# A change to a kernel

A Trainium2 kernel in raw Bass. Each change is traced through the code before it is run; then its result is given, and at the end why.

## The inputs

From the reference program:

~~~python
kernel_name = 'mk_gnn_resnorm_d4_gnn_r64_2af222'
~~~

The reference program's inputs, by name, type and shape:

~~~text
x: float32 [100000, 128]
src: int32 [25000]
dst: int32 [25000]
edge_type_8: int32 [25000]
L0_gnn_W: float32 [3, 128, 128]
L0_gnn_att_src: float32 [3, 4, 32]
L0_gnn_att_dst: float32 [3, 4, 32]
L0_gnn_bias: float32 [3, 128]
L1_gnn_W: float32 [128, 256]
L1_gnn_b: float32 [128]
L2_gnn_weight: float32 [8, 128, 128]
L2_gnn_self_loop_weight: float32 [128, 128]
L2_gnn_bias: float32 [128]
L3_gnn_Wq: float32 [128, 128]
L3_gnn_bq: float32 [128]
L3_gnn_Wk: float32 [128, 128]
L3_gnn_bk: float32 [128]
L3_gnn_Wv: float32 [128, 128]
L3_gnn_bv: float32 [128]
L3_gnn_Wo: float32 [128, 128]
L3_gnn_bo: float32 [128]
~~~

## The kernel

This version passes the check below. Parts that the changes do not touch are left out, as marked.

~~~python
from contextlib import ExitStack
from itertools import chain
import numpy as np
import concourse.bass as bass
from concourse import mybir
F32 = mybir.dt.float32
BF16 = mybir.dt.bfloat16
I32 = mybir.dt.int32
ALU = mybir.AluOpType
ACT = mybir.ActivationFunctionType
AX = mybir.AxisListType
P = 128
D = 128
T = 4
ROWS = P * T
# ... lines 16 to 18 left out
RELS = 8
CHOICES = RELS - 1
AHEADS = 8
AD = D // AHEADS
LN_EPS = 1e-5
# ... lines 24 to 31 stand in the diff
B_SAGE, B_REL, B_Q, B_K, B_V, B_O = 5, 6, 7, 8, 9, 10
BIASES = 11
BW = D + HEADS
class Signal:
    def __init__(self, sems, counts, unit, per):
        self.sems, self.counts, self.unit, self.per = sems, counts, unit, per
    def __getitem__(self, k):
        return self.sems[k]
    def at(self, k, u, n=0):
        return (u * self.per + (n + 1)) * self.unit + self.counts[k]
    def before(self, k, u):
        return u * (self.per * self.unit) + self.counts[k]
class Signals:
    def __init__(self, nc, ctx):
        self.nc, self.ctx, self.free, self.lent, self.n = nc, ctx, {"step": [], "dma": [], "gather": []}, [], 0
        self.scopes = 0
    def make(self, strands=STRANDS, per=1, kind="step"):
        unit = 1 if kind == "step" else 16
        sems, counts = [], []
        for _ in range(strands):
            if self.free[kind]:
                sem, count = self.free[kind].pop(0)
            else:
                sem, count = self.ctx.enter_context(self.nc.semaphore(f"{kind}_{self.n}")), 0
                self.n += 1
            sems.append(sem)
            counts.append(count)
        signal = Signal(sems, counts, unit, per)
        self.lent.append((kind, signal))
        return signal
    def dma(self, strands=STRANDS, per=1):
        return self.make(strands, per, "dma")
    def gather(self, strands=STRANDS, per=1):
        return self.make(strands, per, "gather")
    @staticmethod
# ... lines 67 to 69 left out
    def buffers(self, ctx):
        self.scopes += 1
        tag = self.scopes
        return lambda name, shape, dt=F32: ctx.enter_context(self.nc.sbuf_tensor(f"{name}_{tag}", shape, dt))
# ... lines 74 to 76 left out
    def end(self, iterations):
        for kind, s in self.lent:
            for k, sem in enumerate(s.sems):
                n = iterations if isinstance(iterations, int) else iterations[k]
                self.free[kind].append((sem, s.counts[k] + n * s.per * s.unit))
        self.lent = []
def weights_setup(nc, a, w, ps, sig):
    sources = [
# ... lines 85 to 103 left out
    with nc.Block() as block:
        @block.sync
        def _(sp):
# ... lines 107 to 109 left out
            sp.wait_ge(loads[0], loads.at(0, 0, len(sources) - 1))
# ... lines 111 to 120 left out
        def _(pool):
            nc.gpsimd.memset(w.ident[:, :], 0.0).then_inc(cleared[0], 1)
# ... lines 123 to 133 left out
    transposed, masked, scores, scored, rows, hi, mid, mid32, lo, back = (sig.make(1) for _ in range(10))
    split_out, split_in = sig.dma(1, per=3), sig.dma(1)
    with nc.Block() as block:
# ... lines 137 to 152 left out
        def _(dve):
            dve.wait_ge(transposed[0], transposed.at(0, 0))
            nc.vector.tensor_copy(w.gat_t[:, :, :], ps[:, 0, 0:3 * D].rearrange("p (l o) -> p l o", o=D))
            for l in range(GAT_LAYERS):
                for s in range(2):
                    last = nc.vector.tensor_scalar(w.att_heads[:, l, 4 * s:4 * s + 4], w.head_mask[:, :],
                                                   w.att[:, l, s:s + 1], None, ALU.mult)
            last.then_inc(masked[0], 1)
            nc.vector.tensor_tensor(w.sage_own[:, :], ps[:, 1, 0:D], w.ident[:, :], ALU.add)
# ... lines 162 to 166 left out
            for l in (1, 2):
                last = nc.vector.tensor_tensor(w.brow[0:1, B_GAT_SHIFTED[l], 0:D],
                                               w.brow[0:1, B_GAT_SHIFTED[l], 0:D],
                                               ps[0:1, 3, l * D:(l + 1) * D], ALU.subtract)
            last.then_inc(rows[0], 1)
            dve.wait_ge(rows[0], rows.at(0, 0))
            nc.vector.tensor_copy(w.split[0:1, 0], w.brow[:, :, :]).then_inc(hi[0], 1)
            dve.wait_ge(hi[0], hi.at(0, 0))
            nc.vector.tensor_tensor(w.brow[:, :, :], w.brow[:, :, :], w.split[0:1, 0], ALU.subtract).then_inc(mid32[0], 1)
# ... lines 176 to 178 left out
            nc.vector.tensor_tensor(w.brow[:, :, :], w.brow[:, :, :], w.split[0:1, 1], ALU.subtract).then_inc(lo[0], 1)
            dve.wait_ge(lo[0], lo.at(0, 0))
            nc.vector.tensor_copy(w.split[0:1, 2], w.brow[:, :, :]).then_inc(back[0], 1)
            dve.wait_ge(scores[0], scores.at(0, 0))
            for l in range(GAT_LAYERS):
                nc.vector.tensor_copy(w.gat[:, l, D:BW], ps[:, 4, 8 * l:8 * l + 4])
# ... lines 185 to 188 left out
        def _(sp):
            sp.wait_ge(back[0], back.at(0, 0))
            for s in range(3):
                sp.dma_start(w.split_dram[s:s + 1], w.split[0:1, s]).then_inc(split_out[0], 16)
            sp.wait_ge(split_out[0], split_out.at(0, 0, 2))
            sp.dma_start(w.bias3[0:3, :, :], w.split_dram[0:3]).then_inc(split_in[0], 16)
            sp.wait_ge(split_in[0], split_in.at(0, 0))
# ... lines 196 to 229 stand in the diff
            for dst, src in sources:
                sp.dma_start(dst, src).then_inc(loaded[0], 16)
            sp.wait_ge(rowed[0], rowed.at(0, 0))
            for i in range(2):
# ... lines 234 to 275 stand in the diff
def layer_norm_scale(nc, pool, w, moments, scale, k, u, n, summed, powered, ready):
    pool.wait_ge(summed[k], summed.at(k, u, n))
    nc.gpsimd.tensor_tensor(scale[:, k, :], moments[:, k, :, 1], w.eps[:, :], ALU.add).then_inc(powered[k], 1)
# ... lines 279 to 512 stand in the diff
            done = self.nc.vector.tensor_scalar(self.V[:, k, 0, :], self.means(k), LN_EPS, None, ALU.add)
        else:
# ... lines 515 to 598 stand in the diff
    while at:
        head = min(at, key=lambda h: h[0])
        step = next(head[2], None)
        if step is None:
            at.remove(head)
        else:
            head[0] = step
class Edges:
    def __init__(self, n_nodes, n_edges):
        self.n_nodes, self.n_edges = n_nodes, n_edges
        self.chunks = -(-n_edges // (ROWS * STRANDS)) * STRANDS
        self.rounds = self.chunks // STRANDS
        self.tiles = self.chunks * T
        self.rows = self.tiles * P
        self.blocks = -(-self.tiles // P)
        self.padded = self.blocks * P
        self.score_blocks = -(-self.tiles * HEADS // P)
        self.score_tiles = self.score_blocks * P // HEADS
        self.block_rows = [min(P, self.tiles - b * P) for b in range(self.blocks)]
# ... lines 618 to 629 left out
def edge_setup(nc, a, w, e, ps, sig, sb, dense):
    NB, NTP, NT, NS, NTS = e.blocks, e.padded, e.tiles, e.score_blocks, e.score_tiles
# ... lines 632 to 647 left out
    for f, (name, skip) in enumerate((("src", 0), ("dst", 0), ("dst", 1), ("edge_type_8", 0))):
# ... lines 649 to 658 left out
    loaded, filled, padded, converted = sig.dma(1, per=len(srcs)), sig.dma(1, per=2 if e.n_nodes % P else 1), sig.make(1, per=2), sig.make(1)
    turned = sig.make(1)
    whole = e.n_nodes // P
    with nc.Block() as block:
# ... lines 663 to 670 left out
        def _(sp):
            sp.wait_ge(padded[0], padded.at(0, 0, 1))
            for dst, src in srcs:
                sp.dma_start(dst, src).then_inc(loaded[0], 16)
# ... lines 675 to 681 left out
        def _(dve):
            dve.wait_ge(loaded[0], loaded.at(0, 0, len(srcs) - 1))
            nc.vector.tensor_copy(idx_f[:, :, :, :], idx[:, :, :, :]).then_inc(converted[0], 1)
            dve.wait_ge(turned[0], turned.at(0, 0))
# ... lines 686 to 688 left out
        def _(pe):
# ... lines 690 to 693 left out
            last.then_inc(turned[0], 1)
# ... lines 695 to 699 left out
    with nc.Block() as block:
        @block.vector
        def _(dve):
            nc.vector.tensor_tensor(tmp[:, 0, :], col[:, 1, :], col[:, 2, :], ALU.is_equal).then_inc(ready[0], 1)
            dve.wait_ge(ready[0], ready.at(0, 0, 0))
            nc.vector.scalar_tensor_tensor(tmp[:, 1, :], tmp[:, 0, :], BIG, col[:, 1, :], ALU.mult,
                                           ALU.add).then_inc(ready[0], 1)
# ... lines 707 to 720 left out
        def _(sp):
# ... lines 722 to 728 left out
            for b in range(NB):
                rows = e.block_rows[b]
                for s in range(2):
                    sp.dma_start(w.masks_dram[s, b * P * P:b * P * P + rows * P].rearrange("(t e) -> t e", e=P),
                                 masks[0:rows, b, s, :]).then_inc(written[0], 16)
# ... lines 734 to 751 left out
    compared, cut = sig.make(1), sig.make(1)
# ... lines 753 to 816 left out
    sig.lent = held
    sig.end(1)
    step = sig.make(1, per=4)
    stored = sig.dma(1)
    with nc.Block() as block:
        @block.vector
        def _(dve):
# ... lines 824 to 827 left out
            nc.vector.scalar_tensor_tensor(p, p, float(e.rows), n, ALU.add, ALU.subtract).then_inc(step[0], 1)
            dve.wait_ge(step[0], step.at(0, 0, 1))
            nc.vector.tensor_tensor(p, p, q, ALU.mult).then_inc(step[0], 1)
            dve.wait_ge(step[0], step.at(0, 0, 2))
            nc.vector.tensor_tensor(ints[:, 0, 0:NT], p, n, ALU.add).then_inc(step[0], 1)
        @block.sync
        def _(sp):
            sp.wait_ge(step[0], step.at(0, 0, 3))
            sp.dma_start(w.lists_dram[3].rearrange("c p j -> p c j"),
                         ints[:, 0, 0:NT].rearrange("p (c j) -> p c j", j=T)).then_inc(stored[0], 16)
# ... lines 838 to 847 left out
class EdgeLine:
    def __init__(self):
        self.at = Steps("alone")
    def beside(self, eng, kind, n, steps=None, tail=0, norms=None):
        for u in iterations(eng, n, tail, head=2 if norms else 1):
            own = [] if steps is None else [steps(u)]
            if norms and not first(u):
                own.append(norms(u - 1))
            weave(*own)
        if norms:
            weave(norms(n - 1))
def ln_stats(nc, k, stats, src, tallied):
    for j in range(T):
        last = nc.vector.bn_stats(stats[:, k, j, :], src[:, j, :])
# ... lines 862 to 866 left out
        last = nc.vector.bn_aggr(b.moments[:, k, j, :], b.stats[:, k, j, :])
# ... lines 868 to 871 left out
        last = nc.vector.tensor_scalar(dst[:, j, :], src[:, j, :], b.moments[:, k, j, 0:1],
                                       b.scale[:, k, j:j + 1], ALU.subtract, ALU.mult)
    last.then_inc(normed[k], 1)
class Strands:
    def __init__(self, nc, sig, ctx, ps):
        sb = sig.buffers(ctx)
        K = STRANDS
        self.index = sb("chunk_index", [P, K, 2, T], I32)
        self.src = sb("chunk_src", [P, K, T, WIDE])
# ... lines 881 to 891 left out
        self.scale = sb("chunk_scale", [P, K, T])
        self.small = sb("chunk_small", [P, K, 3, T, 2 * HEADS])
        self.spare = sb("chunk_spare", [P, K])
        self.ps = ps
# ... lines 896 to 899 left out
    def tiles(self, bank):
        return bank.rearrange("p (j f) -> p j f", j=T)
def settle(eng, w):
    eng.sem_inc(w.settled, 1)
def turn(nc, w, dst, src, done):
    for j in range(T):
        last = nc.tensor.transpose(dst[:, j * P:(j + 1) * P], src[:, j, 0:D], w.ident[:, :])
    last.then_inc(done, 1)
# ... lines 908 to 910 left out
def gather(nc, rows, table, index, done):
# ... lines 912 to 914 left out
def gat_scores(nc, a, w, e, b, ps, sig, l, old, new):
# ... lines 916 to 919 left out
    rest_in, stored, kept = sig.dma(), sig.dma(), sig.dma(per=2)
    turned, own_turned, copied, own_copied, projected, scored, exped, lowered, elued = (
        sig.make() for _ in range(9))
# ... lines 923 to 969 left out
    with nc.Block() as block:
        @block.sync
        def _(sp):
# ... lines 973 to 1005 left out
            def store(sp, u):
# ... lines 1007 to 1124 left out
def gat_softmax(nc, w, e, ps, sig):
    NS, NTS, NT = e.score_blocks, e.score_tiles, e.tiles
    ctx = ExitStack()
    with ctx:
        sb = sig.buffers(ctx)
# ... lines 1130 to 1141 left out
        turned, back, exped = sig.make(1), sig.make(1), sig.make(1)
# ... lines 1143 to 1243 left out
        last = nc.vector.tensor_scalar(b.same[:, k, j * P:(j + 1) * P], b.same[:, k, j * P:(j + 1) * P],
                                       w.dst_chunk[:, c, j:j + 1], None, ALU.is_equal)
# ... lines 1246 to 1317 left out
def carry_sums(nc, w, e, ps, sig, width):
    NB = e.blocks
    ctx = ExitStack()
    with ctx:
        sb = sig.buffers(ctx)
        ends, outer = sb("end_sums", [P, 2, NB, WIDE]), sb("outer_sums", [P, 2, NB, WIDE])
        cleared, multiplied, copied = sig.make(1), sig.make(1), sig.make(1)
        ends_in, carried = sig.dma(1, per=2 * NB), sig.dma(1, per=2 * NB)
        with nc.Block() as block:
# ... lines 1327 to 1334 left out
            def _(sp):
                sp.wait_ge(cleared[0], cleared.at(0, 0))
                rows = w.ends_rows_dram.rearrange("s c a j f -> s (c a j) f")
# ... lines 1338 to 1364 left out
        last = nc.tensor.matmul(b.wide(k, width)[:, j], b.mask[:, k, j * P:(j + 1) * P], b.carry[:, k, j, 0:width],
                                start=True, stop=True)
    last.then_inc(done, 1)
def gat_finish(nc, w, e, b, sig, l, old, new):
# ... lines 1369 to 1371 left out
    own_in, carry_in, rest_in, stored = sig.dma(), sig.dma(per=2), sig.dma(), sig.dma()
    turned, copied, projected, carried, joined, looped, added, divided, exped, lowered, elued = (
        sig.make() for _ in range(11))
# ... lines 1375 to 1382 left out
    def load(sp, k, u, prev):
# ... lines 1384 to 1397 left out
    with nc.Block() as block:
        @block.sync
        def _(sp):
# ... lines 1401 to 1417 left out
            def store(sp, u):
# ... lines 1419 to 1542 left out
def dst_update(nc, a, w, e, b, ps, sig, kind, old, new, out):
# ... lines 1544 to 1546 left out
    own_in, carry_in, stored = sig.dma(), sig.dma(per=2), sig.gather(per=T) if kind == "att" else sig.dma()
    index_in = sig.dma() if kind == "att" else None
    turned, copied, projected, carried, joined, totalled, inverted, divided = (sig.make() for _ in range(8))
# ... lines 1550 to 1557 left out
    def load(sp, k, u, prev):
# ... lines 1559 to 1583 left out
    with nc.Block() as block:
# ... lines 1585 to 1696 left out
        def _(dve):
# ... lines 1698 to 1760 left out
            def norms(u):
                rows = [b.tiles(b.one(k)) if kind == "sage" else summed_rows[:, k] for k in K]
# ... lines 1763 to 1781 left out
    index_in, gathered, same_in, ends_out, stored = sig.dma(), sig.gather(per=T), sig.dma(), sig.dma(per=2), sig.dma()
    same, added, kept, turned, copied, projected = (sig.make() for _ in range(6))
# ... lines 1784 to 1917 left out
    index_in, gathered, same_in, ends_out, stored = sig.dma(), sig.gather(per=T), sig.dma(), sig.dma(per=2), sig.dma()
    same, added, kept, turned, copied, projected, summed = (sig.make() for _ in range(7))
# ... lines 1920 to 2098 left out
    same, added, kept, turned, copied, own_turned, own_copied = (sig.make() for _ in range(7))
    keyed, queried, query_kept, matched, reduced, clipped, bounded, exped, weighted = (sig.make() for _ in range(9))
# ... lines 2101 to 2290 left out
        return nc.dram_tensor(f"dram_{name}", shape, dt, kind="Internal").ap()
# ... lines 2292 to 2330 left out
        w.line.at = Steps(f"scores{l}")
# ... lines 2332 to 2336 left out
        w.line.at = Steps("sums")
# ... lines 2338 to 2342 left out
        w.line.at = Steps(f"finish{l}")
# ... lines 2344 to 2346 left out
    for kind, old, new in (("sage", t[1], t[2]), ("rel", t[2], t[1]), ("att", t[1], None)):
        w.line.at = Steps(f"{kind}_messages")
# ... lines 2349 to 2359 left out
        w.line.at = Steps("alone" if kind == "att" else f"{kind}_update")
# ... lines 2361 to 2366 left out
        def sb(name, shape, dt=F32):
            return ctx.enter_context(nc.sbuf_tensor(name, shape, dt))
        sig = Signals(nc, ctx)
        w = Weights()
        w.ctx = ctx
        w.ident = sb("identity", [P, P])
        w.ones_col = sb("ones_col", [P, 1])
        w.minus1 = sb("minus1", [P, 1])
        w.power, w.eps = sb("power", [P, T]), sb("eps", [P, T])
# ... lines 2376 to 2378 left out
        w.gat = sb("gat_weights", [P, GAT_LAYERS, BW])
        w.own_scores = sb("own_scores", [P, GAT_LAYERS, 2 * HEADS])
        w.sage_own, w.sage_mean = sb("sage_own", [P, D]), sb("sage_mean", [P, D])
        w.rel = sb("rel_weights", [P, RELS, D])
# ... lines 2383 to 2386 left out
        ps = ctx.enter_context(nc.psum_tensor("banks", [P, 8, ROWS], F32))
        with ExitStack() as tmp:
            def tb(name, shape, dt=F32):
                return tmp.enter_context(nc.sbuf_tensor(name, shape, dt))
# ... lines 2391 to 2399 left out
        w.line = EdgeLine()
# ... lines 2401 to 2413 left out
~~~

## The check

Each version is built for the chip and then run in the instruction-level simulator with its race detector on. The run must end, and the outputs must be finite and agree with the reference within bounds. A version can fail by a data race, a semaphore race, a deadlock, NaN or inf, wrong values, a read of memory that it has not written, or a refusal by the build. The simulator fills memory that was never written with NaN and refuses most reads of bytes that still belong to an earlier tile.

## Change 1, to the kernel above

~~~diff
--- before.py
+++ after.py
@@ -24,8 +24,7 @@
 GAT_LAYERS = 3
 WIDE = D + AHEADS
 FAR = 1e30
-LANES = 3
-GROUPS = 2
+LANES = 6
 STRANDS = 2
 B_GAT = (0, 1, 2)
 B_GAT_SHIFTED = (0, 3, 4)
@@ -196,34 +195,30 @@
             sp.wait_ge(scored[0], scored.at(0, 0))
     sig.end(1)
 def dense_room(nc, w):
-    tiles = GROUPS * T
     room = w.sums[:, :, :, :].rearrange("p c j f -> p (c j f)")
     w.room = room
-    at = 5 * LANES * GROUPS * ROWS
+    at = 5 * LANES * ROWS
     def take(partitions, size):
         nonlocal at
         at += size
         return room[0:partitions, at - size:at]
-    w.rootT = take(tiles, LANES * P).rearrange("p (k r) -> p k r", k=LANES)
-    w.picks = take(tiles, 3 * tiles * D).rearrange("p (i j f) -> p i j f", i=3, j=tiles)
-    w.gat_rows = take(1, GAT_LAYERS * D).rearrange("p (l f) -> p l f", f=D)
-    w.ones_row = take(1, ROWS)
+    w.rootT = take(P, LANES * P).rearrange("p (k r) -> p k r", k=LANES)
+    w.picks = take(P, 3 * T * D).rearrange("p (i j f) -> p i j f", i=3, j=T)
+    w.gat_bias = take(P, 2 * GAT_LAYERS)
     w.centre, w.sage_centred = take(P, D), take(P, D)
-    w.mean_col, w.power8 = take(P, 1), take(P, tiles)
+    w.mean_col, w.half = take(P, 1), take(P, T)
 def dense_weights(nc, a, w, ps, sig, tb):
-    tiles = GROUPS * T
-    cols = tb("bias_columns", [P, 2])
+    cols = tb("bias_columns", [P, GAT_LAYERS + 2])
     turned = tb("sage_turned", [P, D])
     centred = tb("centred_rows", [1, 2, D])
-    sources = [
-        (w.gat_rows[0:1, :, :], a["L0_gnn_bias"].rearrange("(a l) o -> a l o", a=1)),
-        (cols[:, 0:1], a["L1_gnn_b"].rearrange("(o a) -> o a", a=1)),
-        (cols[:, 1:2], a["L3_gnn_bo"].rearrange("(o a) -> o a", a=1)),
-    ]
+    sources = [(cols[:, l:l + 1], a["L0_gnn_bias"][l].rearrange("(o a) -> o a", a=1)) for l in range(GAT_LAYERS)]
+    sources += [(cols[:, GAT_LAYERS + i:GAT_LAYERS + i + 1], a[name].rearrange("(o a) -> o a", a=1))
+                for i, name in enumerate(("L1_gnn_b", "L3_gnn_bo"))]
     loaded = sig.dma(1, per=len(sources))
-    w.rows_dram = nc.dram_tensor("bias_rows_spread", [6, D], F32, kind="Internal").ap()
+    w.rows_dram = nc.dram_tensor("bias_rows_spread", [2, D], F32, kind="Internal").ap()
     cleared, centre_made, summed, rowed, half, half_kept, made, kept = (sig.make(1) for _ in range(8))
-    spread, picked = sig.dma(1, per=2), sig.dma(1, per=3 * tiles)
+    carried, total = sig.make(1, per=2), sig.make(1, per=3)
+    spread, picked = sig.dma(1, per=2), sig.dma(1, per=3 * T)
     with nc.Block() as block:
         @block.sync
         def _(sp):
@@ -234,42 +229,47 @@
                 sp.dma_start(w.rows_dram[i:i + 1, :], centred[0:1, i, :]).then_inc(spread[0], 16)
             sp.wait_ge(cleared[0], cleared.at(0, 0))
             sp.wait_ge(spread[0], spread.at(0, 0, 1))
-            for j in range(tiles):
+            for j in range(T):
                 for i, row in enumerate((w.rows_dram[0:1, :], a["L2_gnn_bias"].rearrange("(a o) -> a o", a=1),
                                          w.rows_dram[1:2, :])):
                     sp.dma_start(w.picks[j:j + 1, i, j, :], row).then_inc(picked[0], 16)
-            sp.wait_ge(picked[0], picked.at(0, 0, 3 * tiles - 1))
+            sp.wait_ge(picked[0], picked.at(0, 0, 3 * T - 1))
         @block.vector
         def _(dve):
             nc.vector.memset(w.picks[:, :, :, :], 0.0).then_inc(cleared[0], 1)
-            nc.vector.memset(w.power8[:, :], -0.5)
+            nc.vector.tensor_scalar(w.centre[:, :], w.ident[:, :], -1.0 / D, None, ALU.add).then_inc(centre_made[0], 1)
+            nc.vector.memset(w.rootT[:, :, :], 0.0)
+            nc.vector.memset(w.half[:, :], 0.5)
             nc.vector.memset(w.mean_col[:, :], 1.0 / D)
-            nc.vector.memset(w.ones_row[:, :], 1.0)
-            nc.vector.tensor_scalar(w.centre[:, :], w.ident[:, :], -1.0 / D, None, ALU.add).then_inc(centre_made[0], 1)
             dve.wait_ge(loaded[0], loaded.at(0, 0, len(sources) - 1))
+            nc.vector.tensor_copy(w.gat_bias[:, 0:1], cols[:, 0:1]).then_inc(total[0], 1)
             dve.wait_ge(summed[0], summed.at(0, 0))
-            nc.vector.tensor_scalar(w.gat_rows[0:1, 0, :], w.gat_rows[0:1, 0, :], 1.0, None, ALU.add)
-            for l in (1, 2):
-                nc.vector.scalar_tensor_tensor(w.gat_rows[0:1, l, :], w.gat_rows[0:1, l, :], 1.0,
-                                               ps[0:1, 0, l * D:(l + 1) * D], ALU.add, ALU.subtract)
             nc.vector.tensor_copy(centred[0:1, :, :], ps[0:1, 1, 0:2 * D].rearrange("p (i o) -> p i o", o=D)
                                   ).then_inc(rowed[0], 1)
             dve.wait_ge(half[0], half.at(0, 0))
             nc.vector.tensor_copy(turned[:, :], ps[:, 2, 0:D]).then_inc(half_kept[0], 1)
+            for l in (1, 2):
+                dve.wait_ge(carried[0], carried.at(0, 0, l - 1))
+                nc.vector.tensor_tensor(w.gat_bias[:, l:l + 1], ps[:, 3 + l, 0:1], cols[:, l:l + 1],
+                                        ALU.add).then_inc(total[0], 1)
+            dve.wait_ge(total[0], total.at(0, 0, 2))
+            nc.vector.tensor_scalar(w.gat_bias[:, 3:6], w.gat_bias[:, 0:3], 1.0, None, ALU.add)
             dve.wait_ge(made[0], made.at(0, 0))
             nc.vector.tensor_copy(w.sage_centred[:, :], ps[:, 3, 0:D]).then_inc(kept[0], 1)
             dve.wait_ge(kept[0], kept.at(0, 0))
         @block.tensor
         def _(pe):
-            for l in (1, 2):
-                nc.tensor.matmul(ps[0:1, 0, l * D:(l + 1) * D], w.ones_col[:, :], w.gat[:, l, 0:D], start=True, stop=True)
             pe.wait_ge(loaded[0], loaded.at(0, 0, len(sources) - 1))
             pe.wait_ge(centre_made[0], centre_made.at(0, 0))
             for i in range(2):
-                last = nc.tensor.matmul(ps[0:1, 1, i * D:(i + 1) * D], cols[:, i:i + 1], w.centre[:, :],
-                                        start=True, stop=True)
+                last = nc.tensor.matmul(ps[0:1, 1, i * D:(i + 1) * D], cols[:, GAT_LAYERS + i:GAT_LAYERS + i + 1],
+                                        w.centre[:, :], start=True, stop=True)
             last.then_inc(summed[0], 1)
             nc.tensor.matmul(ps[:, 2, 0:D], w.sage_own[:, :], w.centre[:, :], start=True, stop=True).then_inc(half[0], 1)
+            for l in (1, 2):
+                pe.wait_ge(total[0], total.at(0, 0, l - 1))
+                nc.tensor.matmul(ps[:, 3 + l, 0:1], w.gat[:, l, 0:D], w.gat_bias[:, l - 1:l], start=True,
+                                 stop=True).then_inc(carried[0], 1)
             pe.wait_ge(half_kept[0], half_kept.at(0, 0))
             nc.tensor.matmul(ps[:, 3, 0:D], turned[:, :], w.centre[:, :], start=True, stop=True).then_inc(made[0], 1)
     sig.end(1)
@@ -279,234 +279,226 @@
     pool.wait_ge(powered[k], powered.at(k, u, n))
     nc.gpsimd.tensor_tensor(scale[:, k, :], scale[:, k, :], w.power[:, :], ALU.pow).then_inc(ready[k], 1)
 class Span:
-    load = -9.0
-    turn, take = 0.0, 1.2
-    layer = (2.6, 6.2, 9.8)
-    exp = (3.7, 7.3, 10.9)
-    elu = (4.6, 8.2, 11.8)
-    join = 13.2
-    centre, square0 = 14.8, 15.4
-    sage, spread0, root0, flip0, flipped0, bias0 = 16.8, 18.7, 19.0, 19.6, 19.9, 20.2
-    square1, keep1 = 20.8, 20.9
-    rel, spread1, root1, flip1, flipped1, bias1 = 22.4, 24.3, 24.6, 25.2, 25.5, 25.8
-    relu = 26.5
-    centre2, square2 = 28.0, 28.6
-    spread2_turn, spread2, root2, flip2, flipped2, bias2 = 30.0, 31.0, 31.3, 31.9, 32.2, 32.5
-    keep3, square3 = 33.0, 34.4
-    back, spread3_turn, spread3, power = 34.6, 35.8, 36.7, 36.9
-    out, store = 38.7, 40.2
-    pace = 17.5
+    pace = 8.2
+    load = -14.0
+    turn, take = -4.6, 0.6
+    layer = (0.8, 5.7, 7.8)
+    exp = (4.5, 7.2, 12.4)
+    low = (3.9, 6.4, 11.9)
+    elu = (4.2, 7.1, 12.1)
+    join = 14.1
+    centre, square0, means0, sage = 15.2, 18.5, 16.4, 17.2
+    value0, root0, flip0, flipped0, bias0 = 18.6, 24.6, 21.3, 22.8, 22.0
+    keep1, square1, means1, rel = 22.2, 23.8, 23.5, 23.6
+    value1, root1, flip1, flipped1, bias1 = 25.4, 28.0, 26.1, 29.7, 29.1
+    relu = 29.6
+    centre2, square2, means2 = 30.6, 34.9, 31.9
+    value2, root2, flip2, flipped2, bias2 = 34.5, 36.5, 35.3, 39.2, 38.1
+    keep3, square3, back, means3 = 39.5, 39.8, 38.6, 39.6
+    value3, power, out, store = 39.8, 43.5, 44.1, 44.5
 class DenseLine:
     def __init__(self, nc, a, w, ps, sig, sb, out):
         self.nc, self.w = nc, w
         n_nodes = a["x"].shape[0]
         self.full = n_nodes // ROWS
         self.groups = -(-n_nodes // ROWS)
-        self.batches = -(-self.groups // GROUPS)
-        assert self.groups % GROUPS == 0 and self.groups == self.full + 1
+        assert self.groups == self.full + 1
         self.last_rows = slice(n_nodes - ROWS, n_nodes)
         self.repeated = (ROWS - (n_nodes - self.full * ROWS)) // T
         self.x, self.out = a["x"], out
         self.ps = ps
-        tiles = GROUPS * T
-        size = LANES * GROUPS * ROWS
+        size = LANES * ROWS
         self.X, self.XT, self.E, self.U, self.Y = (
-            w.room[:, n * size:(n + 1) * size].rearrange("p (k i r) -> p k i r", k=LANES, i=GROUPS) for n in range(5))
-        self.V, self.root = sb("line_v", [P, LANES, 4, tiles]), sb("line_root", [P, LANES, 2, tiles])
+            w.room[:, n * size:(n + 1) * size].rearrange("p (k r) -> p k r", k=LANES) for n in range(5))
+        self.V, self.root = sb("line_v", [P, LANES, 4, T]), sb("line_root", [P, LANES, T])
         self.rootT = w.rootT
-        def per(n):
+        def per(n=1):
             return sig.make(LANES, per=n)
-        self.loaded, self.stored = [sig.dma(LANES) for _ in range(GROUPS)], [sig.dma(LANES) for _ in range(GROUPS)]
-        self.turned, self.taken = per(GROUPS), per(GROUPS)
-        self.layered, self.exped, self.elued = per(3 * GROUPS), per(3 * GROUPS), per(3 * GROUPS)
-        self.joined, self.centred, self.squared = per(GROUPS), per(2 * GROUPS), per(4 * GROUPS)
-        self.spread, self.valued, self.logged, self.rooted = per(4), per(4), per(3), per(4)
-        self.flipped, self.flip_kept = per(3), per(3)
-        self.biased, self.kept1, self.relued, self.kept3 = per(3 * GROUPS), per(GROUPS), per(GROUPS), per(GROUPS)
-        self.backed, self.outed = per(GROUPS), per(GROUPS)
-        self.mean_before = self.in_turn((Span.sage, Span.rel, Span.spread2_turn, Span.spread3_turn))
+        self.loaded, self.stored = sig.dma(LANES), sig.dma(LANES)
+        self.turned, self.taken, self.joined = per(), per(), per()
+        self.layered, self.exped, self.lowered, self.elued = per(3), per(3), per(3), per(3)
+        self.centred, self.squared, self.spread, self.valued = per(2), per(4), per(4), per(4)
+        self.rooted, self.flipped, self.flip_kept, self.biased = per(4), per(3), per(3), per(3)
+        self.kept1, self.relued, self.kept3 = per(), per(), per()
+        self.backed, self.outed = per(), per()
+        self.mean_before = self.in_turn((Span.means0, Span.means1, Span.means2, Span.means3))
         self.flip_before = self.in_turn((Span.flip0, Span.flip1, Span.flip2))
     def in_turn(self, spans):
-        turns = sorted((b * Span.pace + span, b, n) for b in range(self.batches) for n, span in enumerate(spans))
+        turns = sorted((b * Span.pace + span, b, n) for b in range(self.groups) for n, span in enumerate(spans))
         turns = [(b % LANES, b // LANES, n) for _, b, n in turns]
         return dict(zip(turns[1:], turns))
     def rows(self, table, g):
         rows = table[self.last_rows, :] if g == self.full else table[g * ROWS:(g + 1) * ROWS, :]
         return rows.rearrange("(p j) f -> p (j f)", j=T)
-    def bank(self, k, i):
-        return self.ps[:, GROUPS * k + i, :]
+    def bank(self, k):
+        return self.ps[:, k, :]
     def means(self, k):
-        return self.ps[:, GROUPS * LANES, GROUPS * T * k:GROUPS * T * k + GROUPS * T]
+        return self.ps[:, LANES, T * k:T * k + T]
     def roots(self, k):
-        return self.ps[0:GROUPS * T, GROUPS * LANES + 1, P * k:P * k + P]
+        return self.ps[0:T, LANES + 1, P * (k % T):P * (k % T) + P]
     @staticmethod
     def tile(j):
         return slice(j * D, (j + 1) * D)
+    @staticmethod
+    def tiles(ap):
+        return ap.rearrange("p (j f) -> p j f", j=T)
     def sync(self, sp, b):
         k, u = b % LANES, b // LANES
         t = b * Span.pace
         yield t + Span.load
-        for i in range(GROUPS):
-            if u:
-                sp.wait_ge(self.turned[k], self.turned.at(k, u - 1, i))
-            sp.dma_start(self.X[:, k, i, :], self.rows(self.x, b * GROUPS + i)).then_inc(self.loaded[i][k], 16)
+        if u:
+            sp.wait_ge(self.turned[k], self.turned.at(k, u - 1))
+        sp.dma_start(self.X[:, k, :], self.rows(self.x, b)).then_inc(self.loaded[k], 16)
         yield t + Span.store
-        for i in range(GROUPS):
-            g = b * GROUPS + i
-            skip = self.repeated if g == self.full else 0
-            sp.wait_ge(self.outed[k], self.outed.at(k, u, i))
-            sp.dma_start(self.rows(self.out, g)[skip:P, :], self.Y[skip:P, k, i, :]).then_inc(self.stored[i][k], 16)
+        skip = self.repeated if b == self.full else 0
+        sp.wait_ge(self.outed[k], self.outed.at(k, u))
+        sp.dma_start(self.rows(self.out, b)[skip:P, :], self.Y[skip:P, k, :]).then_inc(self.stored[k], 16)
     def sync_end(self, sp):
         for k in range(LANES):
-            u = (self.batches - 1 - k) // LANES
-            for i in range(GROUPS):
-                sp.wait_ge(self.stored[i][k], self.stored[i].at(k, u))
+            sp.wait_ge(self.stored[k], self.stored.at(k, (self.groups - 1 - k) // LANES))
     def tensor_means(self, pe, k, u, n):
+        pe.wait_ge(self.squared[k], self.squared.at(k, u, n))
         if (k, u, n) in self.mean_before:
             lane, round_, which = self.mean_before[k, u, n]
             pe.wait_ge(self.valued[lane], self.valued.at(lane, round_, which))
-        for i in range(GROUPS):
-            pe.wait_ge(self.squared[k], self.squared.at(k, u, n * GROUPS + i))
-            for j in range(T):
-                last = self.nc.tensor.matmul(self.means(k)[:, i * T + j:i * T + j + 1], self.E[:, k, i, self.tile(j)],
-                                             self.w.mean_col[:, :], start=True, stop=True)
+        for j in range(T):
+            last = self.nc.tensor.matmul(self.means(k)[:, j:j + 1], self.E[:, k, self.tile(j)],
+                                         self.w.mean_col[:, :], start=True, stop=True)
         last.then_inc(self.spread[k], 1)
     def tensor_flip(self, pe, k, u, n):
+        pe.wait_ge(self.rooted[k], self.rooted.at(k, u, n))
         if (k, u, n) in self.flip_before:
             lane, round_, which = self.flip_before[k, u, n]
             pe.wait_ge(self.flip_kept[lane], self.flip_kept.at(lane, round_, which))
-        pe.wait_ge(self.rooted[k], self.rooted.at(k, u, n))
-        self.nc.tensor.transpose(self.roots(k), self.root[:, k, 1, :], self.w.ident[:, :]).then_inc(self.flipped[k], 1)
+        self.nc.tensor.transpose(self.roots(k), self.root[:, k, :], self.w.ident[:, :]).then_inc(self.flipped[k], 1)
     def tensor_bias(self, pe, k, u, n):
         pe.wait_ge(self.flip_kept[k], self.flip_kept.at(k, u, n))
-        for i in range(GROUPS):
-            for j in range(T):
-                last = self.nc.tensor.matmul(self.bank(k, i)[:, self.tile(j)], self.w.picks[:, n, i * T + j, :],
-                                             self.rootT[:, k, :], start=False, stop=j == T - 1,
-                                             skip_group_check=n == 2)
-            last.then_inc(self.biased[k], 1)
+        for j in range(T):
+            last = self.nc.tensor.matmul(self.bank(k)[:, self.tile(j)], self.w.picks[:, n, j, :], self.rootT[:, k, :],
+                                         start=False, stop=j == T - 1, skip_group_check=n == 2)
+        last.then_inc(self.biased[k], 1)
     def tensor(self, pe, b):
         nc, w = self.nc, self.w
         k, u = b % LANES, b // LANES
         t = b * Span.pace
-        G = range(GROUPS)
+        def turn():
+            pe.wait_ge(self.loaded[k], self.loaded.at(k, u))
+            if u:
+                pe.wait_ge(self.outed[k], self.outed.at(k, u - 1))
+            for j in range(T):
+                last = nc.tensor.transpose(self.bank(k)[:, self.tile(j)], self.X[:, k, self.tile(j)], w.ident[:, :])
+            last.then_inc(self.turned[k], 1)
+        def layer(l):
+            if l == 0:
+                pe.wait_ge(self.taken[k], self.taken.at(k, u))
+            else:
+                pe.wait_ge(self.elued[k], self.elued.at(k, u, l - 1))
+            nc.tensor.matmul(self.bank(k), w.gat[:, l, 0:D], (self.XT if l == 0 else self.E)[:, k, :],
+                             start=True, stop=True).then_inc(self.layered[k], 1)
+        def centre():
+            pe.wait_ge(self.joined[k], self.joined.at(k, u))
+            nc.tensor.matmul(self.bank(k), w.centre[:, :], self.XT[:, k, :], start=True,
+                             stop=True).then_inc(self.centred[k], 1)
+        def sage():
+            pe.wait_ge(self.squared[k], self.squared.at(k, u, 0))
+            nc.tensor.matmul(self.bank(k), w.sage_centred[:, :], self.XT[:, k, :], start=True, stop=False)
+        def rel():
+            pe.wait_ge(self.kept1[k], self.kept1.at(k, u))
+            nc.tensor.matmul(self.bank(k), w.self_loop[:, :], self.U[:, k, :], start=True, stop=False)
+        def centre2():
+            pe.wait_ge(self.relued[k], self.relued.at(k, u))
+            nc.tensor.matmul(self.bank(k), w.centre[:, :], self.XT[:, k, :], start=True,
+                             stop=True).then_inc(self.centred[k], 1)
+        def back():
+            pe.wait_ge(self.kept3[k], self.kept3.at(k, u))
+            for j in range(T):
+                last = nc.tensor.transpose(self.bank(k)[:, self.tile(j)], self.U[:, k, self.tile(j)], w.ident[:, :])
+            last.then_inc(self.backed[k], 1)
         yield t + Span.turn
-        for i in G:
-            pe.wait_ge(self.loaded[i][k], self.loaded[i].at(k, u))
-            if u:
-                pe.wait_ge(self.outed[k], self.outed.at(k, u - 1, i))
-            for j in range(T):
-                last = nc.tensor.transpose(self.bank(k, i)[:, self.tile(j)], self.X[:, k, i, self.tile(j)], w.ident[:, :])
-            last.then_inc(self.turned[k], 1)
+        turn()
         for l in range(GAT_LAYERS):
             yield t + Span.layer[l]
-            for i in G:
-                if l == 0:
-                    pe.wait_ge(self.taken[k], self.taken.at(k, u, i))
-                else:
-                    pe.wait_ge(self.elued[k], self.elued.at(k, u, (l - 1) * GROUPS + i))
-                nc.tensor.matmul(self.bank(k, i), w.gat_rows[0:1, l, :], w.ones_row[0:1, :], start=True, stop=False)
-                nc.tensor.matmul(self.bank(k, i), w.gat[:, l, 0:D], (self.XT if l == 0 else self.E)[:, k, i, :],
-                                 start=False, stop=True).then_inc(self.layered[k], 1)
+            layer(l)
         yield t + Span.centre
-        for i in G:
-            pe.wait_ge(self.joined[k], self.joined.at(k, u, i))
-            nc.tensor.matmul(self.bank(k, i), w.centre[:, :], self.XT[:, k, i, :], start=True,
-                             stop=True).then_inc(self.centred[k], 1)
+        centre()
+        yield t + Span.means0
+        self.tensor_means(pe, k, u, 0)
         yield t + Span.sage
-        for i in G:
-            pe.wait_ge(self.squared[k], self.squared.at(k, u, i))
-            nc.tensor.matmul(self.bank(k, i), w.sage_centred[:, :], self.XT[:, k, i, :], start=True, stop=False)
-        self.tensor_means(pe, k, u, 0)
+        sage()
         yield t + Span.flip0
         self.tensor_flip(pe, k, u, 0)
         yield t + Span.bias0
         self.tensor_bias(pe, k, u, 0)
         yield t + Span.rel
-        for i in G:
-            pe.wait_ge(self.kept1[k], self.kept1.at(k, u, i))
-            nc.tensor.matmul(self.bank(k, i), w.self_loop[:, :], self.U[:, k, i, :], start=True, stop=False)
+        rel()
+        yield t + Span.means1
         self.tensor_means(pe, k, u, 1)
         yield t + Span.flip1
         self.tensor_flip(pe, k, u, 1)
         yield t + Span.bias1
         self.tensor_bias(pe, k, u, 1)
         yield t + Span.centre2
-        for i in G:
-            pe.wait_ge(self.relued[k], self.relued.at(k, u, i))
-            nc.tensor.matmul(self.bank(k, i), w.centre[:, :], self.XT[:, k, i, :], start=True,
-                             stop=True).then_inc(self.centred[k], 1)
-        yield t + Span.spread2_turn
+        centre2()
+        yield t + Span.means2
         self.tensor_means(pe, k, u, 2)
         yield t + Span.flip2
         self.tensor_flip(pe, k, u, 2)
         yield t + Span.bias2
         self.tensor_bias(pe, k, u, 2)
         yield t + Span.back
-        for i in G:
-            pe.wait_ge(self.kept3[k], self.kept3.at(k, u, i))
-            for j in range(T):
-                last = nc.tensor.transpose(self.bank(k, i)[:, self.tile(j)], self.U[:, k, i, self.tile(j)], w.ident[:, :])
-            last.then_inc(self.backed[k], 1)
-        yield t + Span.spread3_turn
+        back()
+        yield t + Span.means3
         self.tensor_means(pe, k, u, 3)
-    def scalar_square(self, act, k, i, src):
-        self.nc.scalar.activation(self.E[:, k, i, :], src, ACT.Square).then_inc(self.squared[k], 1)
-    def scalar_root(self, act, k, u, n):
-        act.wait_ge(self.valued[k], self.valued.at(k, u, n))
-        self.nc.scalar.activation(self.root[:, k, 0, :], self.V[:, k, n, :], ACT.Ln).then_inc(self.logged[k], 1)
-        act.wait_ge(self.logged[k], self.logged.at(k, u, n))
-        self.nc.scalar.activation(self.root[:, k, 1, :], self.root[:, k, 0, :], ACT.Exp, scale=0.5
-                                  ).then_inc(self.rooted[k], 1)
+    def scalar_flipped(self, act, k, u, n):
+        act.wait_ge(self.flipped[k], self.flipped.at(k, u, n))
+        self.nc.scalar.activation(self.rootT[0:T, k, :], self.roots(k), ACT.Copy).then_inc(self.flip_kept[k], 1)
     def scalar(self, act, b):
         nc, w = self.nc, self.w
         k, u = b % LANES, b // LANES
         t = b * Span.pace
-        G = range(GROUPS)
+        def square(src):
+            nc.scalar.activation(self.E[:, k, :], src, ACT.Square).then_inc(self.squared[k], 1)
         yield t + Span.take
-        for i in G:
-            act.wait_ge(self.turned[k], self.turned.at(k, u, i))
-            nc.scalar.activation(self.XT[:, k, i, :], self.bank(k, i), ACT.Copy).then_inc(self.taken[k], 1)
+        act.wait_ge(self.turned[k], self.turned.at(k, u))
+        nc.scalar.activation(self.XT[:, k, :], self.bank(k), ACT.Copy).then_inc(self.taken[k], 1)
         for l in range(GAT_LAYERS):
             yield t + Span.exp[l]
-            for i in G:
-                act.wait_ge(self.layered[k], self.layered.at(k, u, l * GROUPS + i))
-                nc.scalar.activation(self.E[:, k, i, :], self.bank(k, i), ACT.Exp,
-                                     bias=w.minus1[:, :]).then_inc(self.exped[k], 1)
+            act.wait_ge(self.layered[k], self.layered.at(k, u, l))
+            nc.scalar.activation(self.E[:, k, :], self.bank(k), ACT.Exp,
+                                 bias=w.gat_bias[:, l:l + 1]).then_inc(self.exped[k], 1)
         yield t + Span.square0
-        for i in G:
-            act.wait_ge(self.centred[k], self.centred.at(k, u, i))
-            self.scalar_square(act, k, i, self.bank(k, i))
-        yield t + Span.root0
-        self.scalar_root(act, k, u, 0)
+        act.wait_ge(self.centred[k], self.centred.at(k, u, 0))
+        square(self.bank(k))
+        yield t + Span.flipped0
+        self.scalar_flipped(act, k, u, 0)
         yield t + Span.square1
-        for i in G:
-            act.wait_ge(self.kept1[k], self.kept1.at(k, u, i))
-            act.wait_ge(self.spread[k], self.spread.at(k, u, 0))
-            self.scalar_square(act, k, i, self.U[:, k, i, :])
-        yield t + Span.root1
-        self.scalar_root(act, k, u, 1)
+        act.wait_ge(self.kept1[k], self.kept1.at(k, u))
+        act.wait_ge(self.spread[k], self.spread.at(k, u, 0))
+        square(self.U[:, k, :])
+        yield t + Span.flipped1
+        self.scalar_flipped(act, k, u, 1)
         yield t + Span.square2
-        for i in G:
-            act.wait_ge(self.centred[k], self.centred.at(k, u, GROUPS + i))
-            self.scalar_square(act, k, i, self.bank(k, i))
-        yield t + Span.root2
-        self.scalar_root(act, k, u, 2)
+        act.wait_ge(self.centred[k], self.centred.at(k, u, 1))
+        act.wait_ge(self.spread[k], self.spread.at(k, u, 1))
+        square(self.bank(k))
+        yield t + Span.flipped2
+        self.scalar_flipped(act, k, u, 2)
         yield t + Span.keep3
-        for i in G:
-            act.wait_ge(self.biased[k], self.biased.at(k, u, 2 * GROUPS + i))
-            nc.scalar.activation(self.U[:, k, i, :], self.bank(k, i), ACT.Copy).then_inc(self.kept3[k], 1)
+        act.wait_ge(self.biased[k], self.biased.at(k, u, 2))
+        nc.scalar.activation(self.U[:, k, :], self.bank(k), ACT.Copy).then_inc(self.kept3[k], 1)
         yield t + Span.square3
-        for i in G:
-            act.wait_ge(self.kept3[k], self.kept3.at(k, u, i))
-            act.wait_ge(self.spread[k], self.spread.at(k, u, 2))
-            self.scalar_square(act, k, i, self.U[:, k, i, :])
+        act.wait_ge(self.kept3[k], self.kept3.at(k, u))
+        act.wait_ge(self.spread[k], self.spread.at(k, u, 2))
+        square(self.U[:, k, :])
     def gpsimd(self, pool, b):
         k, u = b % LANES, b // LANES
-        yield b * Span.pace + Span.power
-        pool.wait_ge(self.valued[k], self.valued.at(k, u, 3))
-        self.nc.gpsimd.tensor_tensor(self.root[:, k, 0, :], self.V[:, k, 3, :], self.w.power8[:, :],
-                                     ALU.pow).then_inc(self.rooted[k], 1)
+        for n, span in enumerate((Span.root0, Span.root1, Span.root2, Span.power)):
+            yield b * Span.pace + span
+            pool.wait_ge(self.valued[k], self.valued.at(k, u, n))
+            if n:
+                pool.wait_ge(self.flipped[k], self.flipped.at(k, u, n - 1))
+            self.nc.gpsimd.tensor_tensor(self.root[:, k, :], self.V[:, k, n, :], (self.w.half if n < 3 else self.w.power)[:, :],
+                                         ALU.pow).then_inc(self.rooted[k], 1)
     def vector_value(self, dve, k, u, n):
         dve.wait_ge(self.spread[k], self.spread.at(k, u, n))
         if n == 0:
@@ -515,84 +507,69 @@
             done = self.nc.vector.scalar_tensor_tensor(self.V[:, k, n, :], self.V[:, k, n - 1, :], LN_EPS,
                                                        self.means(k), ALU.mult, ALU.add)
         done.then_inc(self.valued[k], 1)
-    def vector_flipped(self, dve, k, u, n):
-        dve.wait_ge(self.flipped[k], self.flipped.at(k, u, n))
-        self.nc.vector.tensor_copy(self.rootT[:, k, :], self.roots(k)).then_inc(self.flip_kept[k], 1)
     def vector(self, dve, b):
-        nc = self.nc
+        nc, w = self.nc, self.w
         k, u = b % LANES, b // LANES
         t = b * Span.pace
-        G = range(GROUPS)
         for l in range(GAT_LAYERS):
+            yield t + Span.low[l]
+            dve.wait_ge(self.exped[k], self.exped.at(k, u, l))
+            nc.vector.tensor_scalar(self.E[:, k, :], self.E[:, k, :], 1.0, w.gat_bias[:, 3 + l:4 + l], ALU.min,
+                                    ALU.subtract).then_inc(self.lowered[k], 1)
             yield t + Span.elu[l]
-            for i in G:
-                dve.wait_ge(self.exped[k], self.exped.at(k, u, l * GROUPS + i))
-                nc.vector.scalar_tensor_tensor(self.E[:, k, i, :], self.E[:, k, i, :], 1.0, self.bank(k, i), ALU.min,
-                                               ALU.max).then_inc(self.elued[k], 1)
+            dve.wait_ge(self.lowered[k], self.lowered.at(k, u, l))
+            nc.vector.tensor_tensor(self.E[:, k, :], self.E[:, k, :], self.bank(k), ALU.max).then_inc(self.elued[k], 1)
         yield t + Span.join
-        for i in G:
-            dve.wait_ge(self.elued[k], self.elued.at(k, u, 2 * GROUPS + i))
-            nc.vector.tensor_tensor(self.XT[:, k, i, :], self.XT[:, k, i, :], self.E[:, k, i, :],
-                                    ALU.add).then_inc(self.joined[k], 1)
-        yield t + Span.spread0
+        dve.wait_ge(self.elued[k], self.elued.at(k, u, 2))
+        nc.vector.scalar_tensor_tensor(self.XT[:, k, :], self.XT[:, k, :], w.gat_bias[:, 2:3], self.E[:, k, :], ALU.add,
+                                       ALU.add).then_inc(self.joined[k], 1)
+        yield t + Span.value0
         self.vector_value(dve, k, u, 0)
-        yield t + Span.flipped0
-        self.vector_flipped(dve, k, u, 0)
         yield t + Span.keep1
-        for i in G:
-            dve.wait_ge(self.biased[k], self.biased.at(k, u, i))
-            nc.vector.tensor_copy(self.U[:, k, i, :], self.bank(k, i)).then_inc(self.kept1[k], 1)
-        yield t + Span.spread1
+        dve.wait_ge(self.biased[k], self.biased.at(k, u, 0))
+        nc.vector.tensor_copy(self.U[:, k, :], self.bank(k)).then_inc(self.kept1[k], 1)
+        yield t + Span.value1
         self.vector_value(dve, k, u, 1)
-        yield t + Span.flipped1
-        self.vector_flipped(dve, k, u, 1)
         yield t + Span.relu
-        for i in G:
-            dve.wait_ge(self.biased[k], self.biased.at(k, u, GROUPS + i))
-            nc.vector.scalar_tensor_tensor(self.XT[:, k, i, :], self.bank(k, i), 0.0, self.U[:, k, i, :], ALU.max,
-                                           ALU.add).then_inc(self.relued[k], 1)
-        yield t + Span.spread2
+        dve.wait_ge(self.biased[k], self.biased.at(k, u, 1))
+        nc.vector.scalar_tensor_tensor(self.XT[:, k, :], self.bank(k), 0.0, self.U[:, k, :], ALU.max,
+                                       ALU.add).then_inc(self.relued[k], 1)
+        yield t + Span.value2
         self.vector_value(dve, k, u, 2)
-        yield t + Span.flipped2
-        self.vector_flipped(dve, k, u, 2)
-        yield t + Span.spread3
+        yield t + Span.value3
         self.vector_value(dve, k, u, 3)
         yield t + Span.out
-        for i in G:
-            dve.wait_ge(self.backed[k], self.backed.at(k, u, i))
-            dve.wait_ge(self.rooted[k], self.rooted.at(k, u, 3))
-            if u:
-                dve.wait_ge(self.stored[i][k], self.stored[i].at(k, u - 1))
-            nc.vector.tensor_tensor(self.Y[:, k, i, :].rearrange("p (j f) -> p j f", j=T),
-                                    self.bank(k, i).rearrange("p (j f) -> p j f", j=T),
-                                    self.root[:, k, 0, i * T:(i + 1) * T].unsqueeze(2).broadcast_to([P, T, D]),
-                                    ALU.mult).then_inc(self.outed[k], 1)
+        dve.wait_ge(self.backed[k], self.backed.at(k, u))
+        dve.wait_ge(self.rooted[k], self.rooted.at(k, u, 3))
+        if u:
+            dve.wait_ge(self.stored[k], self.stored.at(k, u - 1))
+        nc.vector.tensor_tensor(self.tiles(self.Y[:, k, :]), self.tiles(self.bank(k)),
+                                self.root[:, k, :].unsqueeze(2).broadcast_to([P, T, D]), ALU.mult).then_inc(self.outed[k], 1)
 def dense_pass(nc, a, w, ps, sig, out, beside):
     with ExitStack() as ctx:
         line = DenseLine(nc, a, w, ps, sig, sig.buffers(ctx), out)
-        batches = range(line.batches)
+        groups = range(line.groups)
         with nc.Block() as block:
             @block.sync
             def _(sp):
-                weave(*(line.sync(sp, b) for b in batches))
+                weave(*(line.sync(sp, b) for b in groups))
                 line.sync_end(sp)
             @block.tensor
             def _(pe):
-                weave(*(line.tensor(pe, b) for b in batches))
+                weave(*(line.tensor(pe, b) for b in groups))
             @block.scalar
             def _(act):
-                nc.scalar.preload_act_table_set("natural_log_exp_and_others")
-                weave(*(line.scalar(act, b) for b in batches))
+                weave(*(line.scalar(act, b) for b in groups))
             @block.gpsimd
             def _(pool):
                 def between():
-                    for n, _ in enumerate(beside(pool, line.batches)):
-                        yield n * Span.pace + 20.0
-                weave(between(), *(line.gpsimd(pool, b) for b in batches))
+                    for n, _ in enumerate(beside(pool, line.groups)):
+                        yield n * Span.pace
+                weave(between(), *(line.gpsimd(pool, b) for b in groups))
             @block.vector
             def _(dve):
-                weave(*(line.vector(dve, b) for b in batches))
-        sig.end([-(-(line.batches - k) // LANES) for k in range(LANES)])
+                weave(*(line.vector(dve, b) for b in groups))
+        sig.end([-(-(line.groups - k) // LANES) for k in range(LANES)])
 def weave(*lines):
     at = [[next(line, None), n, line] for n, line in enumerate(lines)]
     at = [head for head in at if head[0] is not None]
~~~

### Trace

1. The diff, hunk by hunk.
 - Constants: `LANES` 3 to 6, `GROUPS` removed.
 - `dense_room`: buffers resized inside `w.sums`; `gat_bias` and `half` added; `gat_rows`, `ones_row` and `power8` removed.
 - `dense_weights`: GAT bias columns, a chained `total`/`carried` pair, PSUM banks 1 to 5.
 - `Span`: new times, `pace = 8.2`.
 - `DenseLine`: one group per lane. Banks 0 to 5 hold data, bank 6 means, bank 7 roots with columns `P * (k % T)`. Semaphores have new `per` values.
 - Roots move to Pool `pow`, flip copies to ScalarE, and ELU is split into `low` and `elu`.
 - `dense_pass`: weaving by group, no table preload.

2. Room. `5 * LANES * ROWS` = 15360 elements, as before (5·3·2·512). The takes add 768 + 1536 + 6 + 256 + 1 + 4 = 2571. Before, they were 384 + 3072 + 384 + 512 + 256 + 1 + 8 = 4617. The total shrinks.

3. `dense_weights`. Does the bias chain close? DVE makes `total` = 1 from column 0. PE waits 1 and writes bank 4 column 0, `carried` = 1. DVE adds column 1, `total` = 2. PE writes bank 5, and DVE reaches 3. `dve.wait_ge(total[0], total.at(0, 0, 2))` precedes the +1 copy. PE reaches `half_kept` only after the layer loop, and DVE increments it before waiting on `carried`, so no cycle. The `sage_centred` product uses bank 3, apart from banks 4 and 5. `w.rootT` is zeroed over 128 partitions, and `picks` likewise, so rows 4 to 127 of the K=128 bias product contribute 0.

4. ELU algebra. With y = z + c: min(exp(y),1) − (c+1), maxed with z, equals ELU(y) − c. Layer 1's bias is W·c0 + b1, and the join adds c2. `gat_bias[:, 3:6]` holds c+1. The algebra closes.

5. Means. `means(k)` spans columns 0 to 23 of bank 6. PE waits `valued` of the previous turn before writing, and DVE reads after `spread`. `rel = 23.6` precedes `means1 = 23.5` in the generator, so means1 is issued just after 23.6. Modulo 8.2 the mean turns are 0, 6.8, 7.1, 7.3. Issued at 7.2, means1 still lies between means3 and means2, so the order matches `mean_before`.

6. Root columns. Lanes 0 and 4 share columns of bank 7. Every flip waits `self.flip_kept[lane]` of the previous flip, so bank 7 has one user at a time. That makes the chain strict: does ScalarE copy the flips in the same order as PE issues them?

7. Flip turns on PE: flip0 at 21.3, flip1 at 26.1, flip2 at 35.3, plus 8.2b. Around b=1 and b=3: flip1(b=2) = 42.5, flip2(b=1) = 43.5, flip0(b=3) = 45.9, flip1(b=3) = 50.7. Thus `flip_before[(3, 0, 0)]` is `(1, 0, 2)`. flip0 of group 3 waits for `flip_kept[1]` at 3.

8. The copies on ScalarE: `flipped2 = 39.2` for b=1 gives decimal 47.4. `flipped0 = 22.8` for b=3 gives 24.6 + 22.8, also decimal 47.4. The decimal values tie, so double rounding decides. If they were exactly equal, `min` in `weave` would take the earlier line, group 1, which is the safe one.

9. Double arithmetic, with u = 2^-49.
 - 8.2 is stored as 8.2 − 0.4u, 39.2 as 39.2 + 1.6u, 22.8 as 22.8 + 0.4u. Between 32 and 64 the spacing is 4u.
 - Group 1: 8.2 + 39.2 = 47.4 + 1.2u. Its neighbours are 47.4 − 0.8u and 47.4 + 3.2u, both 2u away. The lower is (237·2^47 − 1)/5 units, an odd number (even number minus one, over five), so ties-to-even takes the upper: 47.400000000000006.
 - Group 3: 3 · 8.2 = 24.6 − 1.2u. The stored 8.2 is an even count of u, so this is exact at the spacing 2u. Adding 22.8 gives 47.4 − 0.8u, exactly a neighbour: 47.4.
 So group 3's copy has the smaller key.

10. Cross-check for group 0 against group 2: 39.2 + 1.6u against 16.4 − 0.8u + 22.8 + 0.4u = 39.2 − 0.4u. That lies midway between −2.4u and +1.6u. The upper is (196·2^47 + 2)/5, even, so the keys are equal and group 0 goes first. That pair is safe; the 1 and 3 pair is not.

11. Are both heads present when `weave` chooses? The preceding ScalarE steps are square2(b=1) at 8.2 + 34.9 = 43.1 and square0(b=3) at 24.6 + 18.5 = 43.1. Both are issued before 47.4, so both heads wait at the keys of step 9. ScalarE receives `scalar_flipped(act, 3, 0, 0)` first and `scalar_flipped(act, 1, 0, 2)` later.

12. The waits.
 - ScalarE: `act.wait_ge(self.flipped[k], self.flipped.at(k, u, n))` with k=3, n=0 needs one relative increment of `flipped[3]`. Its only source is PE's flip0 of group 3.
 - PE: before that transpose stands `pe.wait_ge(self.flip_kept[lane], self.flip_kept.at(lane, round_, which))` with (1, 0, 2), needing the third increment of `flip_kept[1]`.
 - That increment comes from group 1's flipped2, behind ScalarE's blocked wait.
 Could another producer fill it? Group 1 gives two earlier increments, n=0 and n=1. Group 7 uses lane 1 again, but only later on the same ScalarE queue. The Trainium skill's VectorE page describes sequencer waits and semaphore operations as separate from datapath work, but nothing there lets a later ScalarE instruction pass a blocked one; its PSUM page calls the ScalarE queue strict FIFO. The cycle is closed.

13. Does group 3 exist? `self.groups` is `n_nodes // 512 + 1`. The node count is printed, 100000 in `x: float32 [100000, 128]`, which gives 196 groups. So group 3 exists.

14. The remaining places. The Pool order: root0(b) at 24.6 follows value0 at 18.6. root1 waits `flipped` 0 before overwriting `root`, and `power` waits flip 2. The second wait also keeps PE's read complete. `square2` and `square0` also tie (34.9 and 18.5 + 16.4), but both depend on PE work at 30.6 and 31.6, ahead of means2 at 31.9, so either order is harmless. The next load of `X` waits `turned`; `turn` waits `outed` of the previous round.

15. Weighing. Weights, room, algebra and bank sharing close. The fault is the inversion by one rounding step between ScalarE's two copies, set against PE's strict flip order. It depends on no timing, only on at least four groups. The expected outcome is PE and ScalarE waiting on each other for ever in the first round of lanes.

Verdict before the run: it deadlocks (chance of passing: 7 in 100).

### Result

The version deadlocked.

~~~text
DeadlockException: Deadlock detected!
simulate(): machine quiescent with 53 timeline(s) still parked — deadlock:
  core 0 I-1490: parked on SemWait { wait: SyncWait { sync_type: semaphore, id: 195, ant_name: Some("step_93"), wait_mode: sem_ge_imm, wait_value: Some(3), wait_reg: None }, receive_overhead_ns: 29 }
  core 0 I-15661: parked on SemWait { wait: SyncWait { sync_type: semaphore, id: 191, ant_name: Some("step_89"), wait_mode: sem_ge_imm, wait_value: Some(1), wait_reg: None }, receive_overhead_ns: 8 }
[cut]
~~~

## Trying a fix

Step 12 found this cycle. In the cut message, the wait for 3 on `step_93` fits PE's `flip_kept[1]`, and the wait for 1 on `step_89` fits ScalarE's `flipped[3]`. `flipped2` needs a key clearly below the `flipped0` key two groups later; other printed ties are harmless.

~~~diff
--- before.py
+++ after.py
@@ -294,5 +294,5 @@
     relu = 29.6
     centre2, square2, means2 = 30.6, 34.9, 31.9
-    value2, root2, flip2, flipped2, bias2 = 34.5, 36.5, 35.3, 39.2, 38.1
+    value2, root2, flip2, flipped2, bias2 = 34.5, 36.5, 35.3, 39.1, 38.1
     keep3, square3, back, means3 = 39.5, 39.8, 38.6, 39.6
     value3, power, out, store = 39.8, 43.5, 44.1, 44.5
~~~

Modulo 8.2 the copies now fall at 5.1, 6.3 and 6.4, in the order flip1, flip2, flip0 that PE uses, with a gap far above rounding. No other ScalarE key lies between 6.3 and 6.4, and no count or size changes. Following one full period through all queues shows no second cycle. A race or wrong value hidden behind the deadlock, or left-out edge work, remains the risk. Chance of passing: 88 in 100.

The patched version passed the check.

The run confirms that lowering `flipped2` to 39.1 ends the deadlock, and that no second fault appears in this check; the patched version was not run on a chip. One key moves, no wait is added, and the change keeps all its parts. The tie of `square2` 34.9 with `square0` two groups later stays and needs no mending. The 0.1 gap holds for `pace = 8.2`; another pace needs a new comparison.

## Why change 1 failed

The rule is in the code: `flip_before` lets PE issue a flip only after the copy of the flip before it, so the engine that copies has to take the flips in the order of `in_turn`. Before the change each copy on DVE stood 0.3 behind its flip (19.6 and 19.9, 25.2 and 25.5, 31.9 and 32.2), so both sorts agreed. The Trainium skill's PSUM page calls ScalarE's queue strict FIFO, so a chip would hang too (not run).

The trace in hindsight. The forecast was right, and by the real cause. Steps 9 and 12 decided it, and both hold when recomputed: 47.4 + 1.2u ties and goes to the even upper neighbour, and 47.4 − 0.8u is exact. Step 13 rests on the printed node count; the two waits in the message fit the existence of group 3. The patched version keeps the tied pair of step 14 and passes, which fits its remark.

To carry over. When instruction order on each engine comes from sorting float times, and a wait chain on one engine follows another sort, compare the two orders over several groups, and compute decimal ties in doubles, since one rounding step can invert them.
